# A change to a kernel

A Trainium2 kernel in raw Bass. Each change is traced through the code before it is run; then its result is given, and at the end why.

## The inputs

From the reference program:

~~~python
kernel_name = 'mk_decoder_preln_d1_seqx_r4_ae3bd0'
~~~

The reference program's inputs, by name, type and shape:

~~~text
x: float32 [8, 256, 256]
ctx_1024: float32 [8, 77, 256]
mask_BxSxS2_bk1: bool [8, 256, 77]
L0_attn_W_q: float32 [256, 256]
L0_attn_W_k: float32 [256, 256]
L0_attn_W_v: float32 [256, 256]
L0_attn_W_o: float32 [256, 256]
L0_xattn_W_Q: float32 [256, 1024]
L0_xattn_W_K: float32 [256, 1024]
L0_xattn_W_V: float32 [256, 1024]
L0_xattn_W_O: float32 [1024, 256]
L0_ffn_W_fc: float32 [1024, 256]
L0_ffn_b_fc: float32 [1024]
L0_ffn_A_fc: float32 [16, 256]
L0_ffn_B_fc: float32 [1024, 16]
L0_ffn_W_proj: float32 [256, 1024]
L0_ffn_b_proj: float32 [256]
L0_ffn_A_proj: float32 [16, 1024]
L0_ffn_B_proj: float32 [256, 16]
~~~

## The kernel

This version passes the check below. Parts that the changes do not touch are left out, as marked.

~~~python
from contextlib import ExitStack
import numpy as np
import concourse.bass as bass
from concourse import mybir
P = 128
F32 = mybir.dt.float32
F32R = mybir.dt.float32r
BF16 = mybir.dt.bfloat16
U8 = mybir.dt.uint8
ALU = mybir.AluOpType
ACT = mybir.ActivationFunctionType
AX_X = mybir.AxisListType.X
# ... lines 13 to 18 left out
def decoder_layer(nc, x, ctxT, mask, wqT, wkT, wvT, woT, wQ, wK, wV, wO, wfcT, bfc, Afc, BfcT,
                  wpjT, bpj, Apj, BpjT, cos, sin, out):
    NB, T, D = x.shape
    QT = T // P
    KD = D // P
    H = 16
    DH = D // H
    HH = H // 2
# ... lines 27 to 30 left out
    DX = XD // H
# ... lines 32 to 36 left out
    STK = 3 * DH
    SX = STK + 2
    SCALE = float(DH) ** -0.5
    XSCALE = float(DX) ** -0.5
    with ExitStack() as ctx:
        def sb(name, shape, dt=F32):
            return ctx.enter_context(nc.sbuf_tensor(name, shape, dt))
        def sem(name):
            return ctx.enter_context(nc.semaphore(name))
        bank = ctx.enter_context(nc.psum_tensor("banks", [P, 8, 512], F32))
        def halves(b, w=W):
            return bank[:, b, :].rearrange("p (a n) -> p a n", n=w)
        ident = sb("ident", [P, P])
        ident_bf = sb("ident_bf", [P, P], BF16)
        causal_qk = sb("causal_qk", [P, 2, P], BF16)
        cos_t = sb("cos_t", [P, T])
        sin_t = sb("sin_t", [P, T])
# ... lines 54 to 58 left out
        low_shapes = {"wqkv": [P, KD, 3 * D], "wo": [P, KD, D], "wq2": [P, KD, XD], "wo2": [P, XM, D],
                      "wfc": [P, KD, F], "wpj": [P, FM, D], "q2": [P, XM, T], "k2": [P, KW]}
        with ExitStack() as before:
            raws, raws_hi = ({name: before.enter_context(nc.sbuf_tensor(name + part, [P, int(np.prod(shape[1:]))], F32))
                              for name, shape in low_shapes.items()} for part in ("_raw", "_raw_hi"))
# ... lines 64 to 73 left out
        xaT = pair("xaT", [P, KD, T])
        rot = sb("rot", [P, 2, 2, T])
        rot_s = pair("rot_s", [P, 2, 2, T])
        unnorm = rot[:].rearrange("p a b t -> p (a b) t")
        attn = sb("attn", [P, QT, D])
        attn_s = [v[:] for v in pair("attn", [P, KD, T])]
        rc_a = sb("rc_a", [P, QT, H])
        q_stack = sb("q_stack", [P, HH, T], F32R)
        k_stack = sb("k_stack", [P, HH, T], F32R)
        v_aug = sb("v_aug", [P, QT, H, 32])
        probs = sb("probs", [P, 8, 3 * P])
# ... lines 85 to 92 stand in the diff
        mv_b = sb("mv_b", [P, QT, 2])
        rs_b = sb("rs_b", [P, QT, 1])
        xbT = pair("xbT", [P, KD, T])
        hid = q2
        v2w = sb("v2", [P, XD])
        v2 = v2w[0:S2]
        mask_u8 = sb("mask_u8", [P, QT, S2], U8)
        mask_bf = sb("mask_bf", [P, QT, 2, S2], BF16)
        mx2 = sb("mx2", [P, 2, 4, 2])
        sm2 = sb("sm2", [P, 2, 4, 2])
        rc2 = sb("rc2", [P, 2, 4, 2])
        c2 = pair("c2", [P, 2, T])
        LOAD = KD * XD
        work = sb("work", [P, max(2 * LOAD, 4 * T + 16 * S2 + 3 * QT * D)])
        o = 4 * T
        p2T = work[0:S2, 0:o].rearrange("p (h t) -> p h t", t=T)
        gl = work[:, 0:o].rearrange("p (r a t) -> p r a t", r=2, t=T)
# ... lines 110 to 128 left out
        up_x = sb("up_x", [P, T], F32R)
# ... lines 130 to 133 left out
        rot_dram = nc.dram_tensor("rot_dram", [2, 2, 2, P, T], F32, kind="Internal").ap()
        v2_dram = nc.dram_tensor("v2_dram", [NS, XD], F32, kind="Internal").ap()
        block = ctx.enter_context(nc.Block())
        trig_ld, const_ld, const_ok, k2_zero = sem("trig_ld"), sem("const_ld"), sem("const_ok"), sem("k2_zero")
        weights = ("qkv", "ctx", "wk", "wv", "wo", "fc", "pj", "wo2", "wq")
        w_ld = [sem(f"{w}_ld") for w in weights]
        w_hi = [sem(f"{w}_hi") for w in weights]
        w_lo = [sem(f"{w}_lo") for w in weights]
        kx_ps, kx_ok, kx_st = sem("kx_ps"), sem("kx_ok"), [sem(f"kx_st{g}") for g in range(2)]
        vx_ps, vx_ok, vx_st = sem("vx_ps"), sem("vx_ok"), sem("vx_st")
        lora_ld, lora_rows_ld, down_ps, lora_add = sem("lora_ld"), sem("lora_rows_ld"), sem("down_ps"), sem("lora_add")
        up_zero, up_a_ok, up_b_ok = sem("up_zero"), sem("up_a_ok"), sem("up_b_ok")
        up_ps, up_hi, up_lo = sem("up_ps"), sem("up_hi"), sem("up_lo")
        wmax_ok, wmax_all = [sem("fc_max"), sem("pj_max")], [sem("fc_max_all"), sem("pj_max_all")]
        wstep = [sem("fc_step"), sem("pj_step")]
        waited_sp, waited_dve, waited_pool = sem("waited_sp"), sem("waited_dve"), sem("waited_pool")
        x_ld, xres_ld = sem("x_ld"), sem("xres_ld")
        lna_st, lna_mv, lna_rs, xn_a_ok = sem("lna_st"), sem("lna_mv"), sem("lna_rs"), sem("xn_a_ok")
        xaT_ps, xaT_hi, xaT_lo = sem("xaT_ps"), sem("xaT_hi"), sem("xaT_lo")
        qk_ps, v_ps, v_ok = sem("qk_ps"), sem("v_ps"), sem("v_ok")
        trig, rot_ok, rot_hi, rot_lo = sem("trig"), sem("rot_ok"), sem("rot_hi"), sem("rot_lo")
        rot_st, stack_ld, shift_ld = sem("rot_st"), sem("stack_ld"), sem("shift_ld")
        s_ps, s_max = sem("s_ps"), sem("s_max")
        m_split, mT_ps, mT_ok = sem("m_split"), sem("mT_ps"), sem("mT_ok")
        st_ps, p_ok, pv_ps, causal_ok = sem("st_ps"), sem("p_ok"), sem("pv_ps"), sem("causal_ok")
        u_ok, ut_ps, rca_ok, att_ok = sem("u_ok"), sem("ut_ps"), sem("rca_ok"), sem("att_ok")
        atT_ps, att_hi, att_lo = sem("atT_ps"), sem("att_hi"), sem("att_lo")
        lna_ve, lnb_ve = sem("lna_ve"), sem("lnb_ve")
        o_ps, x1_ok = sem("o_ps"), sem("x1_ok")
        lnb_st, lnb_mv, lnb_rs, xn_b_ok = sem("lnb_st"), sem("lnb_mv"), sem("lnb_rs"), sem("xn_b_ok")
        xbT_ps, xbT_hi, xbT_lo = sem("xbT_ps"), sem("xbT_hi"), sem("xbT_lo")
        mask_ld, mask_ok, k2_ld, v2_ld = sem("mask_ld"), sem("mask_ok"), sem("k2_ld"), sem("v2_ld")
        k2_hi, k2_lo = sem("k2_hi"), sem("k2_lo")
        q2_ps, q2_hi, q2_lo = sem("q2_ps"), sem("q2_hi"), sem("q2_lo")
        s2_ps, mx2_ok, sub_ok, e2_ok = sem("s2_ps"), sem("mx2_ok"), sem("sub_ok"), sem("e2_ok")
        sm2_ok, rc2_ok, nrm_ok = sem("sm2_ok"), sem("rc2_ok"), sem("nrm_ok")
        t2_ps, p2T_ok, c2_ps, c2_hi, c2_lo = (sem(n) for n in ("t2_ps", "p2T_ok", "c2_ps", "c2_hi", "c2_lo"))
# ... lines 171 to 179 stand in the diff
                for i in range(2, NB - 2):
                    step(i, i - 1, i + 1, i + 2)
                step(NB - 2, NB - 3, NB - 1, None)
                step(NB - 1, NB - 2, None, None)
                drain(NB - 1)
            return run
        STACK_DMAS = 16
        QKV_W, CTX_W, WK_W, WV_W, WO_W, FC_W, PJ_W, WO2_W, WQ_W = range(9)
# ... lines 188 to 205 left out
        def _(sp):
# ... lines 207 to 235 left out
            def store_rotated(n):
                sp.wait_ge(stack_ld, 16 * STACK_DMAS * n)
                sp.sem_inc(waited_sp, 1)
                for w in range(2):
                    for piece, done in ((0, rot_hi), (1, rot_lo)):
                        sp.wait_ge(done, 2 * n + w + 1)
                        sp.sem_inc(waited_sp, 1)
                        sp.dma_start(rot_dram[w, piece].rearrange("j x t -> x j t"),
                                     rot_s[piece][:, w].bitcast(F32)).then_inc(rot_st, 16)
            def stacks(n, half):
                if half == 0:
                    sp.wait_ge(rot_st, 16 * 4 * (n + 1))
                    sp.sem_inc(waited_sp, 1)
                if not (isinstance(n, int) and n == 0):
                    sp.wait_ge(st_ps, HH * (n - 1) + HH // 2 * (half + 1))
                    sp.sem_inc(waited_sp, 1)
                part = slice(half * HH // 2, (half + 1) * HH // 2)
                for w, (stack, pieces, one) in enumerate(((q_stack, 0, 2 * DH), (k_stack, DH, 0))):
                    rows = rot_dram[w].rearrange("c j (i g p) t -> p (c j i) g t", g=HH, p=2)
                    for p in range(2):
                        at = 64 * p + pieces
                        sp.dma_start(stack[at:at + 2 * DH, part, :].bitcast(F32),
                                     rows[p, :, part]).then_inc(stack_ld, 16)
                        at = 64 * p + one
                        sp.dma_start(stack[at:at + DH, part, :].bitcast(F32),
                                     rows[p, 0:DH, part]).then_inc(stack_ld, 16)
            def residual_input(a):
# ... lines 263 to 274 stand in the diff
                        sp.wait_ge(kx_st[g], K_STORES[g])
                    sp.wait_ge(k2_zero, 1)
                sp.wait_ge(mask_ok, b)
                sp.sem_inc(waited_sp, 1)
                sp.dma_start(mask_u8[:], mask[b].rearrange("(q p) s -> p q s", p=P)).then_inc(mask_ld, 16)
                sp.wait_ge(s2_ps, 4 * b)
                sp.sem_inc(waited_sp, 1)
                for p in range(2):
# ... lines 283 to 286 left out
            def context_values(b):
                if isinstance(b, int) and b == 0:
# ... lines 289 to 292 left out
            def first():
# ... lines 294 to 308 left out
                store_keys(1)
                load_x(2)
                lora_columns()
                store_keys(2)
                store_keys(3)
                store_keys(4)
                weight(WO2_W)
                store_keys(5)
# ... lines 317 to 323 stand in the diff
                context(0)
                stacks(1, 0)
                context_values(0)
                stacks(1, 1)
# ... lines 328 to 334 stand in the diff
            def step(a, b, n, m):
                A, N, M = (e is not None for e in (a, n, m))
                if N:
                    store_rotated(n)
                if A:
                    residual_input(a)
# ... lines 341 to 347 stand in the diff
                    stacks(n, 0)
                    stacks(n, 1)
            def drain(b):
                pass
            elements(first, step, drain)(sp)
        @block.gpsimd
        def _(pool):
            pool.memset(ident[:], 0.0)
            pool.memset(causal_qk[:], 0.0).then_inc(const_ok, 1)
            pool.wait_ge(const_ok, 1)
            pool.affine_select(out=ident[:], in_=ident[:], compare_op=ALU.not_equal, fill=1.0, base=0,
# ... lines 359 to 362 left out
            pool.tensor_copy(ident_bf[:], ident[:]).then_inc(const_ok, 1)
# ... lines 364 to 392 left out
            def rotate(a, w):
                pool.wait_ge(trig, 2 * a + w + 1)
                if w == 0 and not (isinstance(a, int) and a < 2):
# ... lines 396 to 400 left out
                if w == 0 and not (isinstance(a, int) and a == 0):
                    pool.wait_ge(rot_st, 16 * 4 * a)
# ... lines 403 to 412 left out
            def causal(a, g):
                pool.wait_ge(p_ok, HH * a + g + 1)
# ... lines 415 to 421 left out
            def residual_bias(b):
                if isinstance(b, int) and b == 0:
# ... lines 424 to 515 left out
        def _(pe):
# ... lines 517 to 522 left out
            def keys(m):
# ... lines 524 to 526 left out
                for half in range(2):
                    n = 2 * m + half
                    if n >= 4:
                        pe.wait_ge(kx_ok, n - 3)
                    for k in range(KD):
                        mm = product(bank[:, 3 + n % 4, 0:HS], both(wk2, slice(None), k, slice(m * P, m * P + P)),
                                     both(ctx_s, slice(None), k, slice(half * HS, (half + 1) * HS)),
                                     k == 0, k == KD - 1)
                    mm.then_inc(kx_ps, 1)
            def values2(t):
# ... lines 537 to 540 left out
                for half in range(2):
                    n = 2 * t + half
                    if n >= 4:
                        pe.wait_ge(vx_ok, n - 3)
                    for k in range(KD):
                        mm = product(bank[0:rows, 3 + n % 4, :], both(ctx_s, slice(None), k, slice(t * P, t * P + rows)),
                                     both(wfc, slice(None), k, slice(half * 512, (half + 1) * 512)),
                                     k == 0, k == KD - 1)
                    mm.then_inc(vx_ps, 1)
            def lora_down(c):
# ... lines 551 to 555 left out
                for j in range(2):
                    m = 2 * c + j
                    mm = pe.matmul(bank[:, 7, j * D:(j + 1) * D], lora_a[:, m * P:(m + 1) * P], x2[0:R, 1, :],
                                   start=True, stop=True)
                mm.then_inc(down_ps, 1)
            def transpose_a(a):
                if isinstance(a, int) and a == 0:
                    pe.wait_ge(const_ok, 7)
                pe.wait_ge(xn_a_ok, a + 1)
                if isinstance(a, int) and a == 1:
                    pe.wait_ge(trig, 2)
                if not (isinstance(a, int) and a < 2):
                    pe.wait_ge(att_ok, a - 1)
                for k in range(KD):
                    for q in range(QT):
                        mm = pe.transpose(bank[:, 1, k * T + q * P:k * T + (q + 1) * P],
                                          xn_a[:, q, k * P:(k + 1) * P], ident[:])
                mm.then_inc(xaT_ps, 1)
            def project(a, w):
                if w == 0:
                    pe.wait_ge(xaT_hi, a + 1)
                    pe.wait_ge(xaT_lo, a + 1)
                    if isinstance(a, int) and a == 0:
# ... lines 579 to 581 left out
                for j in range(2):
                    for k in range(KD):
                        mm = product(halves(2 - w)[:, j, :],
                                     both(wqkv, slice(None), k, slice(w * D + j * P, w * D + (j + 1) * P)),
                                     both(xaT, slice(None), k), k == 0, k == KD - 1)
                mm.then_inc(qk_ps, 1)
            def project_v(a):
                pe.wait_ge(trig, 2 * a + 1)
                for q in range(QT):
                    for k in range(KD):
                        mm = product(halves(2)[:, q, :], both(xaT, slice(None), k, slice(q * P, (q + 1) * P)),
                                     both(wqkv, slice(None), k, slice(2 * D, 3 * D)), k == 0, k == KD - 1)
                mm.then_inc(v_ps, 1)
            def scores(a, g, rotated):
                if g == 0:
                    pe.wait_ge(stack_ld, 16 * STACK_DMAS * (a + 1))
                    pe.wait_ge(trig, 2 * rotated)
                    if not (isinstance(a, int) and a == 0):
                        pe.wait_ge(xbT_lo, 2 * a - 1)
                elif g == 1:
# ... lines 602 to 609 stand in the diff
                for q in (1, 0):
                    for p in range(2):
                        rows = slice(64 * p, 64 * p + STK)
                        keys_q = (q + 1) * P
# ... lines 614 to 631 stand in the diff
                        mm = pe.matmul(halves(bk + p)[:, 1 - k, k * P:T], k_stack[rows, g, k * P:(k + 1) * P],
                                       q_stack[rows, g, k * P:T], start=(k == 1), stop=(k == 0), skip_group_check=True)
                mm.then_inc(st_ps, 1)
            def weigh(a, g):
# ... lines 636 to 641 stand in the diff
                for j in range(4):
                    pe.matmul(dst[32 * j:32 * j + 32, :], v_aug[:, 0, 4 * g + j, :],
                              probs[:, (4 * g + j) % 8, P:3 * P], start=True, stop=False, skip_group_check=True)
                for j in range(4):
                    mm = pe.matmul(dst[32 * j:32 * j + 32, P:T], v_aug[:, 1, 4 * g + j, :],
                                   probs[:, (4 * g + j) % 8, 0:P], start=False, stop=True, skip_group_check=True)
                mm.then_inc(pv_ps, 1)
            def turn_a(a):
                pe.wait_ge(u_ok, 2 * a + 2)
                for q in range(QT):
                    for g in range(4):
                        mm = pe.transpose(bank[:, q, g * P:(g + 1) * P], unnorm[:, g, q * P:(q + 1) * P], ident[:])
                mm.then_inc(ut_ps, 1)
            def turn_back_a(a):
                pe.wait_ge(att_ok, a + 1)
                for k in range(KD):
                    for q in range(QT):
                        mm = pe.transpose(bank[:, 0, k * T + q * P:k * T + (q + 1) * P],
                                          attn[:, q, k * P:(k + 1) * P], ident[:])
                mm.then_inc(atT_ps, 1)
            def output_a(a):
                pe.wait_ge(att_hi, a + 1)
                pe.wait_ge(att_lo, a + 1)
                if isinstance(a, int) and a == 0:
                    pe.wait_ge(w_lo[WO_W], 1)
                for q in range(QT):
                    for k in range(KD):
                        mm = product(halves(0)[:, q, :], both(attn_s, slice(None), k, slice(q * P, (q + 1) * P)),
                                     both(wo, slice(None), k), k == 0, k == KD - 1)
                mm.then_inc(o_ps, 1)
            def transpose_b(b, n):
                pe.wait_ge(xn_b_ok, 2 * b + n + 1)
                for k in range(KD):
                    for q in range(QT):
                        mm = pe.transpose(bank[:, 7 * n, k * T + q * P:k * T + (q + 1) * P],
                                          xn_b[:, q, k * P:(k + 1) * P], ident[:])
                mm.then_inc(xbT_ps, 1)
            def queries(b, g):
                if g == 0:
# ... lines 681 to 683 left out
                    if isinstance(b, int) and b == 0:
                        pe.wait_ge(w_lo[WQ_W], 1)
                        pe.wait_ge(vx_ok, 2 * VT)
                for c in range(2):
                    m = 2 * g + c
                    for k in range(KD):
                        mm = product(halves(3 + g)[:, c, :], both(wq2, slice(None), k, slice(m * P, (m + 1) * P)),
                                     both(xbT, slice(None), k), k == 0, k == KD - 1)
                mm.then_inc(q2_ps, 1)
            def scores2(b, g):
# ... lines 694 to 699 left out
                for c in range(2):
# ... lines 701 to 705 left out
                    for q in range(QT):
                        mm = product(dst[:, q, :], both(q2, slice(None), m, slice(q * P, (q + 1) * P)),
                                     both(k2, slice(None), slice(m * PAIR, m * PAIR + W)), False, q == QT - 1,
                                     skip_group_check=True)
                mm.then_inc(s2_ps, 1)
            def transpose2(b, g):
# ... lines 712 to 716 left out
                for c in range(2):
                    for p in range(2):
                        for q in range(QT):
                            mm = pe.transpose(bank[0:S2, 5 + c, p * T + q * P:p * T + (q + 1) * P],
                                              sc2[g % 2][:, c * QT + q, p, :], ident[:])
# ... lines 722 to 732 left out
            def output2(b, g):
                if g == 0:
                    pe.wait_ge(y_ok, b)
                    if isinstance(b, int) and b == 0:
# ... lines 737 to 740 left out
                for c in range(2):
                    m = 2 * g + c
                    for q in range(QT):
                        mm = product(halves(7)[:, q, :], both(c2, slice(None), c, slice(q * P, (q + 1) * P)),
                                     both(wo2, slice(None), m), m == 0 and q == 0, m == XM - 1,
                                     skip_group_check=True)
                mm.then_inc(o2_ps, 1)
            def narrow(b):
                pe.wait_ge(xbT_hi, 2 * b + 2)
                pe.wait_ge(xbT_lo, 2 * b + 2)
                if isinstance(b, int) and b == 0:
                    pe.wait_ge(up_a_ok, 2)
                for k in range(KD):
                    for piece in range(2):
                        mm = pe.matmul(bank[:, 7, 0:T], up_a[:, k, :], xbT[piece][:, k, :],
                                       start=(k == 0 and piece == 0), stop=(k == KD - 1 and piece == 1))
                mm.then_inc(up_ps, 1)
            def hidden(b, g):
                if g == 0:
                    pe.wait_ge(c2_lo, 4 * b + 4)
                    pe.wait_ge(up_lo, b + 1)
                    if isinstance(b, int) and b == 0:
# ... lines 763 to 773 left out
            def project_down(b, g):
                pe.wait_ge(hid_lo, 4 * b + g + 1)
                if g == 0 and isinstance(b, int) and b == 0:
                    pe.wait_ge(w_lo[PJ_W], 1)
                for c in range(2):
                    m = 2 * g + c
                    for q in range(QT):
                        mm = product(halves(7)[:, q, :], both(hid, slice(None), m, slice(q * P, (q + 1) * P)),
                                     both(wpj, slice(None), m), m == 0 and q == 0, m == FM - 1,
# ... lines 783 to 785 left out
            def first():
# ... lines 787 to 794 left out
                keys(2)
                keys(3)
                project(1, 1)
                keys(4)
                scores(0, 0, 2)
                keys(5)
                scores(0, 1, 2)
                scores(0, 2, 2)
# ... lines 803 to 814 stand in the diff
                shifted(0, 1)
                shifted(0, 2)
                weigh(0, 0)
                shifted(0, 3)
                values2(3)
                shifted(0, 4)
                lora_down(0)
                shifted(0, 5)
# ... lines 823 to 846 left out
                scores(1, 2, 3)
                transpose2(0, 0)
                lora_down(3)
                scores(1, 3, 3)
                weigh2(0, 0)
                scores2(0, 2)
                scores(1, 4, 3)
                transpose2(0, 1)
# ... lines 855 to 860 stand in the diff
                scores(1, 6, 3)
                weigh2(0, 2)
                scores(1, 7, 3)
# ... lines 864 to 870 stand in the diff
                shifted(1, 2)
                shifted(1, 3)
                transpose_b(0, 1)
                weigh(1, 0)
                shifted(1, 4)
                weigh(1, 1)
                narrow(0)
                shifted(1, 5)
# ... lines 879 to 895 left out
            def step(a, b, n, m):
# ... lines 897 to 916 left out
                    scores(a, 2, rotated)
                weigh2(b, 0)
                if A:
                    scores(a, 3, rotated)
                scores2(b, 2)
                transpose2(b, 1)
                if A:
                    scores(a, 4, rotated)
# ... lines 925 to 930 stand in the diff
                if A:
                    scores(a, 6, rotated)
                output2(b, 1)
                weigh2(b, 2)
                if A:
                    scores(a, 7, rotated)
# ... lines 937 to 943 stand in the diff
                    shifted(a, 0)
                    shifted(a, 1)
                    shifted(a, 2)
                    shifted(a, 3)
                    shifted(a, 4)
                transpose_b(b, 1)
                if A:
                    weigh(a, 0)
# ... lines 952 to 1012 left out
        def _(act):
# ... lines 1014 to 1020 left out
            def keys(m):
                for half in range(2):
                    n = 2 * m + half
                    act.wait_ge(kx_ps, n + 1)
                    act.activation(k_slots[m][:, half * HS:(half + 1) * HS], bank[:, 3 + n % 4, 0:HS],
                                   ACT.Copy).then_inc(kx_ok, 1)
            def values2(t):
# ... lines 1028 to 1030 left out
                for half in range(2):
                    n = 2 * t + half
                    act.wait_ge(vx_ps, n + 1)
                    act.activation(v_stage[t][0:rows, half * 512:(half + 1) * 512], bank[0:rows, 3 + n % 4, :],
                                   ACT.Copy).then_inc(vx_ok, 1)
            def copy(dst, src, done):
                act.activation(dst, src, ACT.Copy).then_inc(done, 1)
            def xaT_part(a):
                act.wait_ge(xaT_ps, a + 1)
                act.wait_ge(v_ps, a)
                copy(xaT[0][:].rearrange("p k t -> p (k t)"), bank[:, 1, :], xaT_hi)
            def values(a):
                act.wait_ge(v_ps, a + 1)
                act.wait_ge(pv_ps, 4 * a)
                copy(v_aug[:, :, :, 0:DH], halves(2).rearrange("p q (h d) -> p q h d", h=H), v_ok)
            def rotated(a, w):
                act.wait_ge(rot_ok, 2 * a + w + 1)
# ... lines 1048 to 1057 stand in the diff
                    if g == 0:
                        act.wait_ge(pv_ps, 4 * a)
# ... lines 1060 to 1066 stand in the diff
            def unnormalised(a, c, rotated):
                act.wait_ge(pv_ps, 4 * a + 2 * c + 2)
                if c == 0:
                    act.wait_ge(rot_lo, 2 * rotated)
                copy(unnorm[:, 2 * c:2 * c + 2], halves(2), u_ok)
            def attention_hi(a):
                act.wait_ge(atT_ps, a + 1)
                copy(attn_s[0].rearrange("p k t -> p (k t)"), bank[:, 0, :], att_hi)
            def xbT_part(b, n):
                act.wait_ge(xbT_ps, 2 * b + n + 1)
                act.wait_ge(fc_ps if n == 0 else q2_ps, 4 * b + 4 * n)
                copy(xbT[0][:].rearrange("p k t -> p (k t)"), bank[:, 7 * n, :], xbT_hi)
            def queries(b, g):
# ... lines 1080 to 1082 left out
                copy(q2[0][:, 2 * g:2 * g + 2], halves(3 + g), q2_hi)
            def context_keys(b):
                act.wait_ge(k2_ld, 16 * 2 * (b + 1))
                for hi, raw in zip(own_keys(k2[0]), own_keys(raws["k2"])):
                    copy(hi, raw, k2_hi)
# ... lines 1088 to 1090 left out
            def probabilities2(b, g):
# ... lines 1092 to 1096 left out
                copy(p2T.rearrange("p (c a) t -> p c (a t)", c=2), bank[0:S2, 5:7, :], p2T_ok)
            def context_hi(b, g):
                act.wait_ge(c2_ps, 4 * b + g + 1)
                act.wait_ge(o2_ps, 4 * b + g)
                copy(c2[0][:], halves(5), c2_hi)
            def narrow(b):
                act.wait_ge(up_ps, b + 1)
                act.wait_ge(fc_ps, 4 * b)
                copy(up_x[:], bank[:, 7, 0:T], up_hi)
            def hidden(b, g):
                act.wait_ge(fc_ps, 4 * b + g + 1)
                if g == 0:
                    if isinstance(b, int) and b == 0:
# ... lines 1110 to 1120 left out
                copy(hid[0][:, 2 * g:2 * g + 2], gl[:, g % 2], hid_hi)
            def first():
# ... lines 1123 to 1129 left out
                split_hi(WK_W)
                keys(0)
                xaT_part(1)
                keys(1)
                keys(2)
                keys(3)
                rotated(1, 0)
                keys(4)
# ... lines 1138 to 1146 stand in the diff
                exponentials(0, 0, 2)
                exponentials(0, 1, 2)
                exponentials(0, 2, 2)
                exponentials(0, 3, 2)
                values2(2)
                values2(3)
                exponentials(0, 4, 2)
                exponentials(0, 5, 2)
                values2(4)
# ... lines 1156 to 1166 left out
                queries(0, 1)
                rotated(2, 0)
                queries(0, 2)
                exponentials2(0, 0)
                queries(0, 3)
                rotated(2, 1)
                exponentials2(0, 1)
                probabilities2(0, 0)
                context_hi(0, 0)
# ... lines 1176 to 1187 stand in the diff
                exponentials(1, 2, 3)
                exponentials(1, 3, 3)
                xbT_part(0, 1)
                exponentials(1, 4, 3)
                unnormalised(1, 0, 3)
                narrow(0)
                exponentials(1, 5, 3)
                exponentials(1, 6, 3)
# ... lines 1196 to 1205 left out
            def step(a, b, n, m):
# ... lines 1207 to 1213 left out
                    rotated(n, 0)
                    rotated(n, 1)
                queries(b, 2)
                exponentials2(b, 0)
                queries(b, 3)
                probabilities2(b, 0)
                exponentials2(b, 1)
                context_hi(b, 0)
# ... lines 1222 to 1233 stand in the diff
                    exponentials(a, 1, turned)
                    exponentials(a, 2, turned)
                    exponentials(a, 3, turned)
                xbT_part(b, 1)
                if A:
                    exponentials(a, 4, turned)
                    exponentials(a, 5, turned)
                narrow(b)
# ... lines 1242 to 1285 left out
        def _(dve):
# ... lines 1287 to 1299 left out
            def quantise(n, k, part):
                w = raw_of[k]
                dve.wait_ge(wstep[n], 2 + part)
                if part == 0:
                    dve.tensor_scalar(w, w, winv[:, n:n + 1], ROUND, ALU.mult, ALU.add).then_inc(wstep[n], 1)
                elif part == 1:
# ... lines 1306 to 1310 left out
            def up_weights():
# ... lines 1312 to 1317 left out
                low(up_a[:, :, 96:96 + R], up_raw[:], up_a[:, :, 96:96 + R], up_a_ok)
            def up_rows():
# ... lines 1320 to 1325 left out
                low(up_b[64:96, :], lora_b[64:96, :], up_b[64:96, :], up_b_ok)
            def narrow_lo(b):
                dve.wait_ge(up_hi, b + 1)
                low(up_x[32:64, :], bank[32:64, 7, 0:T], up_x[32:64, :], up_lo)
            def add_lora(n, k, c):
# ... lines 1331 to 1333 left out
                dve.scalar_tensor_tensor(out=w, in0=bank[:, 7, :], scalar=LORA_SCALE, in1=w,
# ... lines 1335 to 1354 left out
            def low(dst, src, hi, done):
                dve.tensor_tensor(dst, src, hi.bitcast(F32), ALU.subtract).then_inc(done, 1)
# ... lines 1357 to 1364 left out
            def xaT_part(a):
                dve.wait_ge(xaT_hi, a + 1)
                low(xaT[1][:].rearrange("p k t -> p (k t)"), bank[:, 1, :],
                    xaT[0][:].rearrange("p k t -> p (k t)"), xaT_lo)
            def rotary(a, w):
                dve.wait_ge(qk_ps, 2 * a + w + 1)
                if w == 0:
                    if isinstance(a, int) and a == 0:
# ... lines 1373 to 1375 left out
                    if not (isinstance(a, int) and a < 2):
                        dve.wait_ge(pv_ps, 4 * (a - 1))
                else:
                    dve.wait_ge(rot_ok, 2 * a + w)
                for dst, table in ((tcos, cos_t), (tsin, sin_t)):
                    last = dve.tensor_tensor(dst, halves(2 - w),
                                             table[:].rearrange("p t -> p () t").broadcast_to([P, 2, T]), ALU.mult)
                last.then_inc(trig, 1)
            def maxima(a, h):
# ... lines 1385 to 1401 stand in the diff
                dve.reciprocal(rc_a[:], u[:, :, :, DH]).then_inc(rca_ok, 1)
                dve.wait_ge(rca_ok, a + 1)
                for q in range(QT):
                    last = dve.tensor_tensor(attn[:, q, :].rearrange("p (h d) -> p h d", h=H), u[:, q, :, 0:DH],
                                             rc_a[:, q].rearrange("p h -> p h ()").broadcast_to([P, H, DH]), ALU.mult)
                last.then_inc(att_ok, 1)
            def attention_lo(a):
                dve.wait_ge(att_hi, a + 1)
                low(attn_s[1].rearrange("p k t -> p (k t)"), bank[:, 0, :],
# ... lines 1411 to 1416 left out
            def context_keys(b):
                for p, (lo, raw, hi) in enumerate(zip(own_keys(k2[1]), own_keys(raws["k2"]), own_keys(k2[0]))):
                    dve.wait_ge(k2_hi, 2 * b + p + 1)
                    low(lo, raw, hi, k2_lo)
# ... lines 1421 to 1430 left out
            def norm_b(b, n):
                dve.wait_ge(xbT_ps, 2 * b + n)
                if n == 0 and isinstance(b, int) and b == 0:
                    dve.wait_ge(vx_st, 16 * VT)
                norm(x1 if n == 0 else x2, xn_b, mv_b, rs_b, sems_b, 2 * b + n)
            def xbT_part(b, n):
                dve.wait_ge(xbT_hi, 2 * b + n + 1)
                low(xbT[1][:].rearrange("p k t -> p (k t)"), bank[:, 7 * n, :],
                    xbT[0][:].rearrange("p k t -> p (k t)"), xbT_lo)
            def queries(b, g):
                dve.wait_ge(q2_hi, 4 * b + g + 1)
                low(q2[1][:, 2 * g:2 * g + 2], halves(3 + g), q2[0][:, 2 * g:2 * g + 2], q2_lo)
            def softmax2(b, g):
                r = g % 2
                dve.wait_ge(s2_ps, 4 * b + g + 1)
                ps = bank[:, 3:5, :].rearrange("p c (q n) -> p (c q) n", q=2)[:, :, 0:PAIR] \
# ... lines 1447 to 1461 left out
            def context_lo(b, g):
                dve.wait_ge(c2_hi, 4 * b + g + 1)
                low(c2[1][:], halves(5), c2[0][:], c2_lo)
# ... lines 1465 to 1468 left out
            def hidden_lo(b, g):
                dve.wait_ge(hid_hi, 4 * b + g + 1)
                low(hid[1][:, 2 * g:2 * g + 2], gl[:, g % 2], hid[0][:, 2 * g:2 * g + 2], hid_lo)
# ... lines 1472 to 1476 left out
            def first():
# ... lines 1478 to 1490 left out
                rotary(1, 0)
                rotary(1, 1)
                maxima(0, 0)
                maxima(0, 1)
                maxima(0, 2)
                maxima(0, 3)
                maxima(0, 4)
                statistics_a(2)
# ... lines 1499 to 1504 stand in the diff
                maxima(0, 10)
                maxima(0, 11)
                maxima(0, 12)
                split_lo(WO_W)
# ... lines 1509 to 1515 stand in the diff
                split_lo(WQ_W)
                up_weights()
                norm_a(2)
                add_lora(1, PJ_W, 0)
                statistics_a(3)
                attention(0)
                add_lora(1, PJ_W, 1)
                attention_lo(0)
# ... lines 1524 to 1540 left out
                sums2(0, 0)
                queries(0, 3)
                maxima(1, 3)
                softmax2(0, 1)
                maxima(1, 4)
                maxima(1, 5)
                maxima(1, 6)
                sums2(0, 1)
                add_lora(1, PJ_W, 3)
# ... lines 1550 to 1555 stand in the diff
                largest(0, FC_W)
                sums2(0, 2)
                context_lo(0, 1)
                softmax2(0, 3)
                maxima(1, 10)
                maxima(1, 11)
                sums2(0, 3)
                maxima(1, 12)
                maxima(1, 13)
# ... lines 1565 to 1571 stand in the diff
                residual_b(0)
                statistics_b(0, 1)
                norm_b(0, 1)
                quantise(0, FC_W, 1)
                xbT_part(0, 1)
                quantise(0, FC_W, 2)
                up_rows()
                context_keys(1)
                narrow_lo(0)
# ... lines 1581 to 1592 left out
            def step(a, b, n, m):
# ... lines 1594 to 1609 left out
                if A:
                    maxima(a, 2)
                softmax2(b, 1)
                if A:
                    maxima(a, 3)
                    maxima(a, 4)
                sums2(b, 1)
                context_lo(b, 0)
                if A:
# ... lines 1619 to 1624 stand in the diff
                sums2(b, 2)
                if A:
                    maxima(a, 9)
                context_lo(b, 1)
                if A:
                    maxima(a, 10)
                    maxima(a, 11)
                softmax2(b, 3)
                if A:
                    maxima(a, 12)
                sums2(b, 3)
                context_lo(b, 2)
                if A:
# ... lines 1638 to 1644 stand in the diff
                residual_b(b)
                statistics_b(b, 1)
                norm_b(b, 1)
                xbT_part(b, 1)
                narrow_lo(b)
                hidden_lo(b, 0)
                if M:
                    norm_a(m)
                if A:
# ... lines 1654 to 1700 left out
def rotary_tables(tokens, head_width, repeat):
    half = head_width // 2
    theta = np.float32(10000.0) ** (np.float32(-2.0) * np.arange(half, dtype=np.float32) / np.float32(head_width))
# ... lines 1704 to 1706 left out
def kernel(x, ctx_1024, mask_BxSxS2_bk1, L0_attn_W_q, L0_attn_W_k, L0_attn_W_v, L0_attn_W_o, L0_xattn_W_Q,
# ... lines 1708 to 1711 left out
    H = 16
    nb, tokens, d = x.shape
    hw = d // H
    def rotary_order(w):
        w = np.asarray(w).reshape(H // 2, 2, hw // 2, 2, d)
        return w.transpose(4, 3, 2, 0, 1).reshape(d, d)
    cos, sin = rotary_tables(tokens, hw, H)
    f = L0_ffn_W_fc.shape[0]
    laid = {
# ... lines 1721 to 1723 left out
        "wvT": np.asarray(L0_attn_W_v).T, "woT": np.asarray(L0_attn_W_o).T,
        "wQ": L0_xattn_W_Q, "wK": L0_xattn_W_K, "wV": L0_xattn_W_V, "wO": L0_xattn_W_O,
        "wfcT": np.asarray(L0_ffn_W_fc).T, "bfc": np.asarray(L0_ffn_b_fc).reshape(f // P, P).T,
        "Afc": np.asarray(L0_ffn_A_fc).T, "BfcT": np.asarray(L0_ffn_B_fc).T,
        "wpjT": np.asarray(L0_ffn_W_proj).T, "bpj": np.asarray(L0_ffn_b_proj).reshape(1, d),
        "Apj": L0_ffn_A_proj, "BpjT": np.asarray(L0_ffn_B_proj).T, "cos": cos, "sin": sin,
# ... lines 1730 to 1740 left out
~~~

## The check

Each version is built for the chip and then run in the instruction-level simulator with its race detector on. The run must end, and the outputs must be finite and agree with the reference within bounds. A version can fail by a data race, a semaphore race, a deadlock, NaN or inf, wrong values, a read of memory that it has not written, or a refusal by the build. The simulator fills memory that was never written with NaN and refuses most reads of bytes that still belong to an earlier tile. The race detector takes semaphore waits and drains, with what follows from them, as order. Queue order serves between TensorE's matmuls and transposes, except in the row-tile case below; on another engine it does not order a compute instruction's write after an earlier compute instruction's read, whatever the distance. It also counts as data races, when nothing orders them, two engines on one PSUM bank and 32-partition quadrant, reads included; two matmuls from different row tiles of one tiling mode into one bank and quadrant; and two Pool instructions in which different Q7 cores both read or both write the same 16 partitions, the cores being counted from each operand's start partition. A wait on an engine's compute instruction covers its earlier compute instructions. Most reads of SBUF or PSUM bytes last written under another tensor's name are refused, padding included.

## Change 1, to the kernel above

~~~diff
--- before.py
+++ after.py
@@ -85,8 +85,8 @@
         tcos = probs[:, 0:4, :].rearrange("p a b -> p (a b)")[:, 0:2 * T].rearrange("p (j t) -> p j t", j=2)
         tsin = probs[:, 4:8, :].rearrange("p a b -> p (a b)")[:, 0:2 * T].rearrange("p (j t) -> p j t", j=2)
         mneg = sb("mneg", [P, 3, 2, HH])
-        mneg_s = sb("mneg_s", [P, QT, 2, 2, HH], F32R)
-        mnegT = sb("mnegT", [32, T], F32R)
+        mneg_s = sb("mneg_s", [P, 2, QT, 2, 2, HH // 2], F32R)
+        mnegT = sb("mnegT", [64, T], F32R)
         x1 = sb("x1", [P, QT, D])
         x2 = sb("x2", [P, QT, D])
         st_b = sb("st_b", [P, QT, 6])
@@ -171,9 +171,13 @@
         o2_ps, x2_ok, x2b_ok = sem("o2_ps"), sem("x2_ok"), sem("x2b_ok")
         fc_ps, gl_ok, hid_hi, hid_lo = sem("fc_ps"), sem("gl_ok"), sem("hid_hi"), sem("hid_lo")
         y_ps, y_ok, y_st = sem("y_ps"), sem("y_ok"), sem("y_st")
-        def shifted_banks(a, g):
-            ring = (0,) if isinstance(a, int) and a == 0 else (0, 5)
-            return len(ring), ring[g % len(ring)]
+        def score_bank(h):
+            return (h if h < 10 else h + 1) % 3
+        MAX_BANKS = (1, 2)
+        def shifted_bank(a, g):
+            if a == 0 or g < 3:
+                return 0, 1
+            return (5, 2) if g % 2 else (0, 2)
         def elements(first, step, drain):
             def run(eng):
                 first()
@@ -263,12 +267,13 @@
                 sp.wait_ge(x1_ok, a)
                 sp.sem_inc(waited_sp, 1)
                 sp.dma_start(x_res[:], x[a].rearrange("(q p) d -> p q d", p=P)).then_inc(xres_ld, 16)
-            def shifts(a):
-                sp.wait_ge(mT_ok, a + 1)
+            def shifts(a, half):
+                sp.wait_ge(mT_ok, 2 * a + half + 1)
                 sp.sem_inc(waited_sp, 1)
+                part = slice(half * HH // 2, (half + 1) * HH // 2)
                 for p in range(2):
-                    sp.dma_start(q_stack[64 * p + STK:64 * p + SX, :, :].bitcast(F32),
-                                 mnegT[p * H:(p + 1) * H, :].bitcast(F32)).then_inc(shift_ld, 16)
+                    sp.dma_start(q_stack[64 * p + STK:64 * p + SX, part, :].bitcast(F32),
+                                 mnegT[32 * half + p * HH:32 * half + (p + 1) * HH, :].bitcast(F32)).then_inc(shift_ld, 16)
             def context(b):
                 if isinstance(b, int) and b == 0:
                     for g in range(2):
@@ -317,7 +322,8 @@
                 store_keys(6)
                 biases()
                 store_keys(7)
-                shifts(0)
+                shifts(0, 0)
+                shifts(0, 1)
                 store_rotated(1)
                 load_x(3)
                 weight(FC_W)
@@ -328,7 +334,8 @@
                 context(1)
                 store_rotated(2)
                 context_values(1)
-                shifts(1)
+                shifts(1, 0)
+                shifts(1, 1)
                 stacks(2, 0)
                 stacks(2, 1)
                 residual_input(1)
@@ -341,7 +348,8 @@
                 if M:
                     load_x(m)
                 if A:
-                    shifts(a)
+                    shifts(a, 0)
+                    shifts(a, 1)
                     context(a)
                     context_values(a)
                 if N:
@@ -602,8 +610,10 @@
                     pe.wait_ge(v_ok, a + 1)
                     pe.wait_ge(s_max, H * a + 1)
                 else:
-                    pe.wait_ge(s_max, H * a + 2 * g - 1)
-                banks = ((2 * g) % 3, (2 * g + 1) % 3)
+                    pe.wait_ge(s_max, H * a + (2 * g if g == 5 else 2 * g - 1))
+                if g == 6:
+                    pe.wait_ge(mT_ok, 2 * a + 1)
+                banks = (score_bank(2 * g), score_bank(2 * g + 1))
                 for bk in banks:
                     pe.matmul(bank[:, bk, P:3 * P], ident_bf[:], causal_qk[:].rearrange("p a n -> p (a n)"),
                               start=True, stop=False, skip_group_check=True)
@@ -614,18 +624,20 @@
                         mm = pe.matmul(halves(banks[p])[:, 1 - q, 0:keys_q], q_stack[rows, g, q * P:(q + 1) * P],
                                        k_stack[rows, g, 0:keys_q], start=False, stop=(q == 0), skip_group_check=True)
                 mm.then_inc(s_ps, 1)
-            def transpose_max(a):
-                pe.wait_ge(m_split, 3 * a + 3)
+            def transpose_max(a, half):
+                pe.wait_ge(m_split, 6 * a + 3 * half + 3)
                 for q in range(QT):
-                    mm = pe.transpose(bank[0:32, 0, q * P:(q + 1) * P],
-                                      mneg_s[:, 1 - q].rearrange("p a c h -> p (a c h)").bitcast(F32), ident[:])
+                    mm = pe.transpose(bank[0:H, MAX_BANKS[half], q * P:(q + 1) * P],
+                                      mneg_s[:, half, 1 - q].rearrange("p a c h -> p (a c h)").bitcast(F32), ident[:])
                 mm.then_inc(mT_ps, 1)
             def shifted(a, g):
+                if g % 4 == 0:
+                    pe.wait_ge(shift_ld, 16 * 2 * (2 * a + g // 4 + 1))
                 if g == 0:
-                    pe.wait_ge(shift_ld, 16 * 2 * (a + 1))
-                ring, bk = shifted_banks(a, g)
-                if g >= ring:
-                    pe.wait_ge(p_ok, HH * a + g + 1 - ring)
+                    pe.wait_ge(s_max, H * a + H)
+                bk, back = shifted_bank(a, g)
+                if g >= back and (a == 0 or g != 3):
+                    pe.wait_ge(p_ok, HH * a + g + 1 - back)
                 for k in (1, 0):
                     for p in range(2):
                         rows = slice(64 * p, 64 * p + SX)
@@ -636,6 +648,7 @@
                 pe.wait_ge(causal_ok, HH * a + 2 * g + 2)
                 if g == 0:
                     pe.wait_ge(v_ok, a + 1)
+                    pe.wait_ge(mT_ok, 2 * a + 2)
                 if g == 2:
                     pe.wait_ge(u_ok, 2 * a + 1)
                 dst = halves(2)[:, g % 2, :]
@@ -803,12 +816,13 @@
                 keys(6)
                 scores(0, 3, 2)
                 scores(0, 4, 2)
+                transpose_max(0, 0)
                 scores(0, 5, 2)
                 keys(7)
                 scores(0, 6, 2)
                 scores(0, 7, 2)
                 values2(0)
-                transpose_max(0)
+                transpose_max(0, 1)
                 values2(1)
                 shifted(0, 0)
                 values2(2)
@@ -855,6 +869,7 @@
                 output2(0, 0)
                 weigh2(0, 1)
                 scores2(0, 3)
+                transpose_max(1, 0)
                 scores(1, 5, 3)
                 transpose2(0, 2)
                 output2(0, 1)
@@ -864,7 +879,7 @@
                 transpose2(0, 3)
                 output2(0, 2)
                 weigh2(0, 3)
-                transpose_max(1)
+                transpose_max(1, 1)
                 output2(0, 3)
                 shifted(1, 0)
                 shifted(1, 1)
@@ -925,6 +940,7 @@
                 output2(b, 0)
                 weigh2(b, 1)
                 if A:
+                    transpose_max(a, 0)
                     scores(a, 5, rotated)
                 scores2(b, 3)
                 transpose2(b, 2)
@@ -937,7 +953,7 @@
                 transpose2(b, 3)
                 output2(b, 2)
                 if A:
-                    transpose_max(a)
+                    transpose_max(a, 1)
                 weigh2(b, 3)
                 output2(b, 3)
                 if A:
@@ -1048,10 +1064,11 @@
                 if w == 0 and not (isinstance(a, int) and a == 0):
                     act.wait_ge(rot_st, 16 * 4 * a)
                 copy(rot_s[0][:, w], rot[:, w], rot_hi)
-            def maxima(a):
-                act.wait_ge(mT_ps, a + 1)
-                act.wait_ge(shift_ld, 32 * a)
-                copy(mnegT[:], bank[0:32, 0, 0:T], mT_ok)
+            def maxima(a, half):
+                act.wait_ge(mT_ps, 2 * a + half + 1)
+                if a > 0:
+                    act.wait_ge(shift_ld, 32 * (2 * a + half - 1))
+                copy(mnegT[32 * half:32 * half + H, :], bank[0:H, MAX_BANKS[half], 0:T], mT_ok)
             def exponentials(a, g, rotated):
                 act.wait_ge(st_ps, HH * a + g + 1)
                 if g < 4:
@@ -1060,7 +1077,7 @@
                         act.wait_ge(rot_ok, 2 * rotated)
                 else:
                     act.wait_ge(pv_ps, 4 * a + g // 2 - 1)
-                bk = shifted_banks(a, g)[1]
+                bk = shifted_bank(a, g)[0]
                 n = 2 * g % 8
                 act.activation(probs[:, n:n + 2, :], bank[:, bk:bk + 2, P:4 * P], ACT.Exp,
                                scale=SCALE).then_inc(p_ok, 1)
@@ -1138,9 +1155,10 @@
                 keys(5)
                 rotated(1, 1)
                 keys(6)
+                maxima(0, 0)
                 keys(7)
                 split_hi(WO_W)
-                maxima(0)
+                maxima(0, 1)
                 split_hi(WQ_W)
                 values2(0)
                 values2(1)
@@ -1176,12 +1194,13 @@
                 probabilities2(0, 1)
                 exponentials2(0, 2)
                 context_hi(0, 1)
+                maxima(1, 0)
                 exponentials2(0, 3)
                 probabilities2(0, 2)
                 context_hi(0, 2)
                 probabilities2(0, 3)
                 context_hi(0, 3)
-                maxima(1)
+                maxima(1, 1)
                 context_keys(1)
                 exponentials(1, 0, 3)
                 exponentials(1, 1, 3)
@@ -1222,12 +1241,14 @@
                 probabilities2(b, 1)
                 exponentials2(b, 2)
                 context_hi(b, 1)
+                if A:
+                    maxima(a, 0)
                 probabilities2(b, 2)
                 exponentials2(b, 3)
                 context_hi(b, 2)
                 probabilities2(b, 3)
                 if A:
-                    maxima(a)
+                    maxima(a, 1)
                 context_hi(b, 3)
                 if A:
                     exponentials(a, 0, turned)
@@ -1385,17 +1406,21 @@
                 if h % 2 == 0:
                     dve.wait_ge(s_ps, HH * a + h // 2 + 1)
                 if h == 0:
-                    dve.wait_ge(m_split, 3 * a)
-                dve.tensor_reduce(mneg[:, :, h % 2, h // 2], bank[:, h % 3, 0:3 * P].rearrange("p (c n) -> p c n", n=P),
+                    dve.wait_ge(m_split, 6 * a)
+                dve.tensor_reduce(mneg[:, :, h % 2, h // 2], bank[:, score_bank(h), 0:3 * P].rearrange("p (c n) -> p c n", n=P),
                                   AX_X, ALU.max, negate=True).then_inc(s_max, 1)
-            def split_max(a):
-                dve.wait_ge(s_max, H * a + H)
-                dve.wait_ge(mT_ps, a)
-                dve.tensor_tensor(mneg[:, 1], mneg[:, 0], mneg[:, 1], ALU.min).then_inc(m_split, 1)
-                dve.wait_ge(m_split, 3 * a + 1)
-                dve.tensor_copy(mneg_s[:, :, :, 0, :], mneg[:, 1:3]).then_inc(m_split, 1)
-                dve.wait_ge(m_split, 3 * a + 2)
-                low(mneg_s[:, :, :, 1, :], mneg[:, 1:3], mneg_s[:, :, :, 0, :], m_split)
+            def split_max(a, half):
+                done = 6 * a + 3 * half
+                part = slice(half * HH // 2, (half + 1) * HH // 2)
+                dve.wait_ge(s_max, H * a + HH * (half + 1))
+                if a > 0:
+                    dve.wait_ge(mT_ps, 2 * a + half - 1)
+                dve.tensor_tensor(mneg[:, 1, :, part], mneg[:, 0, :, part], mneg[:, 1, :, part],
+                                  ALU.min).then_inc(m_split, 1)
+                dve.wait_ge(m_split, done + 1)
+                dve.tensor_copy(mneg_s[:, half, :, :, 0, :], mneg[:, 1:3, :, part]).then_inc(m_split, 1)
+                dve.wait_ge(m_split, done + 2)
+                low(mneg_s[:, half, :, :, 1, :], mneg[:, 1:3, :, part], mneg_s[:, half, :, :, 0, :], m_split)
             def attention(a):
                 dve.wait_ge(ut_ps, a + 1)
                 u = bank[:, 0:QT, :].rearrange("p q (h e) -> p q h e", h=H)
@@ -1499,6 +1524,7 @@
                 maxima(0, 5)
                 maxima(0, 6)
                 maxima(0, 7)
+                split_max(0, 0)
                 scale(1, PJ_W)
                 maxima(0, 8)
                 maxima(0, 9)
@@ -1509,7 +1535,7 @@
                 maxima(0, 13)
                 maxima(0, 14)
                 maxima(0, 15)
-                split_max(0)
+                split_max(0, 1)
                 quantise(1, PJ_W, 0)
                 quantise(1, PJ_W, 1)
                 quantise(1, PJ_W, 2)
@@ -1550,6 +1576,7 @@
                 context_lo(0, 0)
                 split_lo(WO2_W)
                 maxima(1, 7)
+                split_max(1, 0)
                 maxima(1, 8)
                 maxima(1, 9)
                 softmax2(0, 2)
@@ -1565,7 +1592,7 @@
                 context_lo(0, 2)
                 maxima(1, 14)
                 maxima(1, 15)
-                split_max(1)
+                split_max(1, 1)
                 context_lo(0, 3)
                 scale(0, FC_W)
                 quantise(0, FC_W, 0)
@@ -1619,6 +1646,7 @@
                     maxima(a, 5)
                     maxima(a, 6)
                     maxima(a, 7)
+                    split_max(a, 0)
                 softmax2(b, 2)
                 if A:
                     maxima(a, 8)
@@ -1638,7 +1666,7 @@
                     maxima(a, 13)
                     maxima(a, 14)
                     maxima(a, 15)
-                    split_max(a)
+                    split_max(a, 1)
                 context_lo(b, 3)
                 if M:
                     statistics_a(m)
~~~

### Trace

1. The diff, in its order.
 - `mneg_s` becomes `[P, 2, QT, 2, 2, 4]`; `mnegT` becomes 64 rows.
 - `score_bank(h)`, `MAX_BANKS = (1, 2)` and `shifted_bank(a, g)` replace `h % 3`, bank 0 and `shifted_banks`.
 - SP: `shifts(a, half)` sends two DMAs per half, all on `shift_ld`; the calls are doubled.
 - PE: `scores` has new waits for g = 5 and g = 6; `transpose_max(a, half)` writes bank 1 or 2; `shifted` waits `shift_ld` at g = 0 and g = 4; `weigh` waits `mT_ok`.
 - PE calls: half 0 goes between scores 4 and 5, half 1 after scores 7.
 - ACT: `maxima(a, half)` writes `mnegT` rows 0:16 or 32:48; `exponentials` takes its bank from `shifted_bank`.
 - DVE: `split_max(a, half)`, with six `m_split` increments per element; the calls are doubled.

2. Layout. The transpose input `mneg_s[:, half, 1 - q]` flattens (a c h) as 2·2·4 = 16 columns, so 16 PSUM rows, matching `bank[0:H]`. Index p·8 + c·4 + h matches `mnegT[32 * half + p * HH : ... + 8]`, and the DMA destination is 2 rows × 4 groups × T. With half = 0 the heads are h = 0..7, so h//2 = 0..3, which is `part` 0:4. The DVE operands `[P,2,2,4]` agree on both sides. ACT writes start at partitions 0 and 32. Shapes and values fit, and every `mnegT` row that is sent has been written.

3. Score banks. h = 0..9 give 0,1,2,0,1,2,0,1,2,0; h = 10..15 give 2,0,1,2,0,1. Pairs for g = 0..7: (0,1),(2,0),(1,2),(0,1),(2,0),(2,0),(1,2),(0,1). Is each bank read before it is overwritten? g = 1 waits s_max 1 (h0, bank 0). g = 4 waits 7 (h5, h6). g = 5 waits 10 (h8, h9). g = 6 waits 11, so h10 in bank 2 is read. g = 7 waits 13, so h11 and h12 are read. A bank passing between row tiles (bank 1: p = 0 at g = 6, p = 1 at g = 7) has its DVE reader's wait in between. All eight close.

4. Bank 1 for the first transpose. Its last head is h7. `split_max(a, 0)` waits s_max H·a + 8, and PE waits `m_split` 6a + 3. DVE then reads h8 and h9 in banks 2 and 0. ACT reads bank 1, and scores 6 waits `mT_ok` 2a + 1 before it writes bank 1. Scores 5 avoids bank 1. Closed by `if g == 6`.

5. Bank 2 for the second transpose. Its last head is h13, and `split_max(a, 1)` waits for all 16 maxima. The next writer is `weigh(a, 0)` through `halves(2)`, which now waits `mT_ok` 2a + 2. Closed.

6. `m_split` counts: element a makes 6a+1..6a+3, then 6a+4..6a+6. The waits done + 1 and done + 2 match the DVE producers. `maxima(a, 0)` waits 6a before rewriting `mneg`. `mneg_s` reuse waits mT_ps 2a − 1 for half 0 and 2a for half 1, which cover that half's previous transpose. Closed.

7. Shifted banks. For a = 0, every g uses bank pair 0,1 and waits the previous p_ok. For a ≥ 1: g0, g1, g2 on 0,1; g3 on 5,6; g4 on 0,1 waiting p_ok 8a + 3 (g2 read); g5 waits 8a + 4 (g3 read); g6 waits 8a + 5; g7 waits 8a + 6. Skipping the wait at g3 leaves only the earlier tenant of banks 5 and 6; `output2(b, 3)` precedes all of these on PE, and its own waits are in left-out lines. The old g1 entered bank 5 at an earlier place, also with no p_ok wait. `shifted(a, 0)` writes banks 0,1 after s_max H·a + 16. No fault is printed here.

8. Deadlock? In `first`, PE issues transpose_max(0,0), scores 5, keys(7), scores 6. Scores 6 needs `maxima(0, 0)`, which ACT runs after keys(6), already issued by PE; DVE runs split_max(0,0) right after maxima(0,7). For element 1, ACT reaches `maxima(1, 0)` after context_hi(0,1), whose weigh2(0,1) precedes the transpose on PE. No cycle shows in the printed lines.

9. `shift_ld`. Each half sends two DMAs, +32. PE waits `16 * 2 * (2 * a + g // 4 + 1)`: for a = 0 that is 32 at g = 0 and 64 at g = 4. Can the 32 be met by other increments than half 0's? SP issues `shifts(0, 0)` after mT_ok 1 and `shifts(0, 1)` after mT_ok 2. What leads to mT_ok 2 is `maxima(0, 1)`, which for a = 0 has no `shift_ld` wait, and before it PE's `transpose_max(0, 1)`, which waits only `m_split` 6. Scores 6 waits mT_ok 1, meaning the copy and not the DMA. Nothing between the two issues waits for half 0 to land.

10. Does PE hold half 1 back? No: `transpose_max(0, 1)` stands before `shifted(0, 0)` in PE's list, so half 1's DMAs may be issued before the wait for 32 is passed. The Trainium skill's DMA page says that completion is not FIFO per issuing engine, and that a wait on a shared semaphore can pass because a later DMA's engine completions fill the count. So 32 may consist of part of half 0 and part of half 1. Then `shifted(0, 0)` to `shifted(0, 3)` read the shift rows of `q_stack`, groups 0:4, with only an ambiguous count behind them.

11. A later element: a = 1 waits 96 at g = 0. `maxima(1, 1)` waits shift_ld 32·2 = 64, only the previous element. Half 0 of element 1 is again uncovered when half 1 is issued. The old code waited for 32(a + 1), the whole total issued until then, so its count was unambiguous; the split removes that. The ACT wait 32(2a − 1) is a partial total too, but ACT's earlier `exponentials(a-1, 4)` follows PE's wait for the full 64a, so reuse of `mnegT` closes.

12. Weighing: banks, shapes, `m_split` and `mT_ok` all close. The `shift_ld` wait at g = 0 is structurally ambiguous in every element, the first included. It would be reported as a wait that different increments can meet; the data race on the `q_stack` shift rows follows from the same cause. The forecast is a semaphore race on `shift_ld`.

Verdict before the run: it fails with a semaphore race (chance of passing: 8 in 100).

### Result

The version failed with a semaphore race.

~~~text
SemaphoreRace: SP (I-132) increments semaphore 175:shift_ld from 32 to 48 and is not ordered after PE (I-1420)'s wait for it >= 32, which can be met by SP (I-128) (incremented it to 16), SP (I-129) (incremented it to 32) and also by SP (I-129) (incremented it to 32) and this update: on hardware the wait may pass after either.
~~~

## Trying a fix

Steps 9 to 11 found it: SP I-128 and I-129 are half 0's sends, I-132 is half 1's first, and PE I-1420 is `shifted(0, 0)`'s wait for 32. Half 1's sends must follow half 0's counted increments; one wait inside `shifts` orders them in every element.

~~~diff
--- before.py
+++ after.py
@@ -270,4 +270,6 @@
             def shifts(a, half):
                 sp.wait_ge(mT_ok, 2 * a + half + 1)
+                if half == 1:
+                    sp.wait_ge(shift_ld, 16 * 2 * (2 * a + 1))
                 sp.sem_inc(waited_sp, 1)
                 part = slice(half * HH // 2, (half + 1) * HH // 2)
~~~

When SP issues half 1, `shift_ld` has reached 64a + 32, so PE's wait at g = 0 counts half 0 alone. The next element's half 0 follows ACT's exponentials of this element, hence PE's wait for 64(a + 1). The new wait needs only DMAs already issued, so it adds no cycle, and `waited_sp` keeps its count. The remaining risk is a hidden second fault in the new bank order, resting partly on left-out lines. Chance of passing: 79 in 100.

The patched version passed the check.

The pass confirms that the added order removes the race and that no second fault shows in the check; the patched version was not run on a chip. The patch cures the fault and keeps the split. It gives up having both halves' DMAs in flight together, and SP's later work also waits for half 0 to land. Another place is PE's wait at g = 0, raised to `16 * 2 * 2 * (a + 1)`, which gives up starting on half 0 alone; that version was not run.

## Why change 1 failed

The rule that decides the case: for a wait for at least a count, an increment that the wait did not count is safe when it is ordered after the wait, or after the increments that the wait counted. Half 1's were ordered after neither. Before the change, the wait for `16 * 2 * (a + 1)` was for everything issued so far. On a chip PE could read stale shift rows of `q_stack`; how often the timing allows it was not measured.

The trace in hindsight. The forecast was right, and steps 9 and 10 decided it. One detail of step 7 is false and changes nothing: at a = 0 not every g waits for the previous p_ok, because `if g >= back` skips g = 0, which waits for `s_max` instead. Recounted: the eight bank pairs in step 3, the `m_split` waits in step 6, the p_ok waits 8a + 3 to 8a + 6 in step 7, and 96 and 64 in step 11 all agree with the code. Step 7 left the earlier tenant of banks 5 and 6 to left-out lines. The patched version's pass settles that for the check, since it keeps the same banks, as well as step 8's deadlock question. It settles nothing about the chip.

To carry over. When one batch of DMAs is split into two that share a semaphore, check for each wait on a partial total that the later batch is issued only after that wait has passed, or only after the increments it counts have all arrived. Either order is enough.
